# A change to a kernel

A Trainium2 kernel in raw Bass. Each change is traced through the code before it is run; then its result is given, and at the end why.

## The inputs

The reference program's inputs, by name, type and shape:

~~~text
x: float32 [8, 256, 256]
ctx_512: float32 [8, 1601, 64]
L0_xattn_Wq: float32 [2048, 256]
L0_xattn_w_kc_q: float32 [16, 128, 192]
L0_xattn_w_kc_kv: float32 [16, 128, 64]
L0_xattn_W_qr: float32 [16, 192, 64]
L0_xattn_W_kr: float32 [16, 64, 64]
L0_xattn_Wo: float32 [256, 2048]
L0_ffn_W_r: float32 [256, 1]
L0_ffn_b_r: float32 [1]
L0_ffn_W1: float32 [256, 1024]
L0_ffn_b1: float32 [1024]
L0_ffn_W2: float32 [1024, 256]
L0_ffn_b2: float32 [256]
L0_ffn_position_ids: int32 [4, 512]
L0_ffn_cache_position: int32 [512]
L1_xattn_Wq: float32 [256, 256]
L1_xattn_Wkv_expand: float32 [512, 64]
L1_xattn_Wout: float32 [256, 256]
L1_ffn_Wg: float32 [256, 8]
L1_ffn_W1: float32 [8, 256, 352]
L1_ffn_W3: float32 [8, 256, 352]
L1_ffn_W2: float32 [8, 352, 256]
L1_ffn_sw1: float32 [256, 352]
L1_ffn_sw3: float32 [256, 352]
L1_ffn_sw2: float32 [352, 256]
~~~

## The kernel

This version passes the check below. Parts that the changes do not touch are left out, as marked.

~~~python
from contextlib import ExitStack
import numpy as np
import concourse.bass as bass
from concourse import mybir
ALU = mybir.AluOpType
ACT = mybir.ActivationFunctionType
F32 = mybir.dt.float32
F16 = mybir.dt.float16
BF16 = mybir.dt.bfloat16
U32 = mybir.dt.uint32
AX = mybir.AxisListType
P = 128
BF_NP = mybir.dt.np(BF16)
B, S, D = 8, 256, 256
L = 1601
ST = S // P
NT = B * ST
DK = D // P
H0, K0, DC, DCQ, R0 = 16, 128, 64, 192, 64
LT = -(-L // P)
LLAST = L - (LT - 1) * P
HALF = DCQ // 2
# ... lines 23 to 25 left out
REM = HALF - (P - HALF)
# ... lines 27 to 30 left out
SHIFT_ROWS = 16
SHIFT_MUL = 1.0 / (SHIFT_ONE * SHIFT_ROWS)
# ... lines 33 to 56 left out
def phase_prepare(nc, ctx, t, keep):
    def sb(name, shape, dt=F32):
        return ctx.enter_context(nc.sbuf_tensor(name, shape, dt))
# ... lines 60 to 64 left out
    w2p = wqk[:, 0:H0 * DK * DCQ].bitcast(F16).rearrange("p (g q) -> p g q", g=NP0)
    wA = w2p[:, :, 0:8 * P].rearrange("p g (t a k) -> p g t a k", t=2, k=P)
    wR = w2p[:, :, 8 * P:12 * P].rearrange("p g (t a k) -> p g t a k", t=2, k=REM)
# ... lines 68 to 122 left out
    def pieces(h, part):
        g, rows = h // 2, w2[:, h, :].rearrange("p (a k) -> p a k", k=HALF)
        if h % 2 == 0:
            return [(wA[:, g, part, :, 0:HALF], rows)]
        return [(wA[:, g, part, :, HALF:P], rows[:, :, 0:P - HALF]),
                (wR[:, g, part, :, :], rows[:, :, P - HALF:HALF])]
    with nc.Block() as block:
        @block.sync
        def _(sp):
            def load_weights(g):
                heads = slice(4 * g, 4 * g + 4)
# ... lines 134 to 137 left out
            def load_context(b):
# ... lines 139 to 141 left out
                sp.dma_start(kv[0:LLAST, b, LT - 1, :], t["ctx_512"][b, (LT - 1) * P:L, :]).then_inc(in_k[b], 16)
# ... lines 143 to 148 left out
            for j in range(2):
                tiles = slice(j * NT // 2, (j + 1) * NT // 2)
# ... lines 151 to 165 left out
            sp.dma_start(keep["tabB"][:], t["tabB"]).then_inc(keep["in_tab"], 16)
# ... lines 167 to 170 left out
            for i, part in enumerate((xh, xl)):
                sp.dma_start(keep["xb"][:, i], part[:, :, 0:S]).then_inc(keep["in_xb"], 16)
# ... lines 173 to 183 left out
            for e in range(2):
                c0 = e * P
                sp.dma_start(t["m_scr"][:, 0:HALF, c0:c0 + DC].rearrange("g p d -> p g d"),
                             mp[:, :, 0, e, :]).then_inc(m_stored, 16)
                sp.dma_start(t["m_scr"][:, HALF:P, c0 + DC:c0 + 2 * DC].rearrange("g p d -> p g d"),
# ... lines 189 to 197 left out
        def _(pool):
# ... lines 199 to 217 left out
            nc.gpsimd.partition_all_reduce(aall[:], amax[:], P, bass.bass_isa.ReduceOp.max
# ... lines 219 to 300 left out
        def _(act):
# ... lines 302 to 318 left out
            def split(h):
                for out, rows in pieces(h, 0):
                    nc.scalar.activation(out, rows, ACT.Copy, scale=w_scale[:, h:h + 1]).then_inc(w_high, 1)
# ... lines 322 to 363 left out
        def _(dve):
# ... lines 365 to 369 left out
            def top_of(b):
                dve.wait_ge(in_k[b], 32)
                nc.vector.tensor_reduce(amax[:, b:b + 1], kv[:, b], AX.XY, ALU.max,
# ... lines 373 to 379 left out
            def split_rest(h):
                dve.wait_ge(w_high, 3 * (h // 2) + 1 + 2 * (h % 2))
                for (out, rows), (high, _) in zip(pieces(h, 1), pieces(h, 0)):
                    nc.vector.scalar_tensor_tensor(out=out, in0=rows, scalar=w_scale[:, h:h + 1], in1=high,
                                                   op0=ALU.mult, op1=ALU.subtract).then_inc(w_low, 1)
            def turn_context(b):
                half, r = DC // 2, rot[1]
                nc.vector.tensor_tensor(r[:, :, 0:half], kv[:, b, :, half:DC], sink[:, :, 0:half], ALU.mult)
                link(nc.vector.tensor_tensor(r[:, :, half:DC], kv[:, b, :, 0:half], sink[:, :, half:DC], ALU.mult))
# ... lines 389 to 433 left out
            link(nc.vector.tensor_reduce(ktop[:], aall[:], AX.X, ALU.max))
# ... lines 435 to 447 left out
            for b in range(POOL_TURNS + 1, B):
                turn_context(b)
def phase_attention0(nc, ctx, t, keep):
    def sb(name, shape, dt=F32):
        return ctx.enter_context(nc.sbuf_tensor(name, shape, dt))
    def sem(name):
# ... lines 454 to 461 stand in the diff
    kk2 = sb("c_kk2", [P, L], F16)
    kkm = sb("c_kkm", [P, L], F16)
    vb = sb("c_vb", [P, LT, 2 * DC + 1], F16)
    ident16 = keep["ident16"]
    kv, kscale = keep["kv"], keep["kscale"]
    tabA, tabB, w2s, ms, xb = (keep[name] for name in ("tabA", "tabB", "w2s", "ms", "xb"))
    in_tab, in_wA, in_wR, in_m, in_xb = (keep[name] for name in ("in_tab", "in_wA", "in_wR", "in_m", "in_xb"))
    wA = w2s[:, 0:4 * P].bitcast(F16).rearrange("p (t c e k) -> p t c e k", t=2, c=DK, e=2)
    wR = w2s[:, 4 * P:6 * P].bitcast(F16).rearrange("p (t c k) -> p t c k", t=2, c=DK)
    ropeB = sb("c_ropeB", [P, 3, S])
    roped = sb("c_roped", [P, 3, S])
    q1 = [sb(f"c_q1_{i}", [P, S], F16) for i in range(AHEAD)]
    q2 = [sb(f"c_q2_{i}", [P, S], F16) for i in range(AHEAD)]
    prob = [sb(f"c_prob{i}", [P, 4 * S if i < 3 else S]) for i in range(4)]
    rest = [sb(f"c_rest{i}", [P, 4 * S if i < 3 else S], F16) for i in range(4)]
    exp_scale = [sb(f"c_exp_scale{i}", [P, 1]) for i in range(AHEAD)]
    mxp = sb("c_mxp", [P, ST, len(CHUNKS)])
    mcol = sb("c_mcol", [P, ST, 2 * SHIFT_ROWS], F16)
    W = 2 * DC + 1
    acc = [sb(f"c_acc{i}", [P, ST, W]) for i in range(2)]
    psS = [ctx.enter_context(nc.psum_tensor(f"c_psS{i}", [P, 1024], F32)) for i in range(2)]
# ... lines 483 to 493 stand in the diff
    qh_done, ql_done = sem("qh_done"), sem("ql_done")
    mx_full, mx_done, mx_joined, mcol_done = sem("mx_full"), sem("mx_done"), sem("mx_joined"), sem("mcol_done")
    shift_full, shift_done = sem("shift_full"), sem("shift_done")
    s_full, exp_done = sem("s_full"), sem("exp_done")
    rest_done = sem("rest_done")
    pv_done = sem("pv_done")
# ... lines 500 to 506 left out
    in_kkm = [sem(f"in_kkm{c}") for c in range(len(CHUNKS))]
    N = B * H0
    GROUPS = [(0, 4), (4, 8), (8, 12), (12, 13)]
    def head(n):
        return n % H0
    def refill_x(queue, b):
        for i, part in enumerate((xh, xl)):
# ... lines 514 to 520 stand in the diff
            queue.dma_start(part[rows, c0:c1], KK1[rows, bass.ds(b * L + c0, c1 - c0)]).then_inc(in_kk[g], 16)
    def refill_values(queue, b, g):
        lo, hi = GROUPS[g]
        queue.dma_start(vb[:, lo:hi, :], V[:, bass.ds(b, 1), lo:hi, :].rearrange("p o t w -> p (o t) w")
                     ).then_inc(in_v[g], 16)
    with nc.Block() as block:
        @block.sync
        def _(sp):
# ... lines 529 to 538 left out
            for c in range(2, len(CHUNKS)):
                refill_maxima(sp, 0, c)
            for p in range(2):
                sp.wait_ge(qA_full, p + 1)
                load_wA(p + 1)
                sp.wait_ge(qR_full, p + 1)
                load_wR(p + 1)
                sp.wait_ge(qk_full, p + 1)
# ... lines 547 to 558 left out
            def step(n, p, u, last=None, x=None):
                if last is not None and u == 3:
# ... lines 561 to 564 left out
                if u % 2 == 0:
                    sp.wait_ge(qA_full, p + 1)
                    load_wA(p + 1)
                else:
                    sp.wait_ge(qR_full, p + 1)
                    load_wR(p + 1)
# ... lines 571 to 577 stand in the diff
                    refill_scores(sp, last, 0)
                if last is not None and u == 3:
                    sp.wait_ge(pv_done, 4 * n + 5)
                    refill_values(sp, last, 0)
# ... lines 582 to 594 stand in the diff
                    refill_scores(sp, last, 1)
                if last is not None and u == 3:
                    sp.wait_ge(pv_done, 4 * n + 7)
                    refill_values(sp, last, 2)
# ... lines 599 to 605 stand in the diff
            def batch_steps(b, following):
                def four(j, last=None, x=None):
                    for u in range(AHEAD):
                        step(b * H0 + j * AHEAD + u, b * NP0 + j * (AHEAD // 2) + (AHEAD + u) // 2, u, last, x)
                with sp.Fori(0, H0 // AHEAD - 2) as j:
                    four(j)
                four(H0 // AHEAD - 2, x=following)
                four(H0 // AHEAD - 1, last=following)
# ... lines 614 to 621 left out
            for u in range(2):
                sp.wait_ge(sent[u], 16 + 16 * (N // 2))
            sp.wait_ge(in_wA, 16 * (N // 2 + 3))
            sp.wait_ge(in_wR, 16 * (N // 2 + 3))
            for g in range(4):
# ... lines 627 to 676 stand in the diff
                lo, hi = GROUPS[g]
# ... lines 678 to 683 stand in the diff
                    r = P if lo + i < LT - 1 else LLAST
                    mm = pe.matmul(psS[g % 2][0:r, i * S:(i + 1) * S],
                                   src[:, (lo + i) * P:(lo + i) * P + r], mov[slot][:, :],
# ... lines 687 to 699 stand in the diff
                    for st in range(ST):
                        c0 = (i - lo) * S + st * P
                        pe.matmul(psV[:, st * W:(st + 1) * W], high[0:r, c0:c0 + P],
                                  vb[0:r, i, :],
                                  start=(i == 0 and st == 0), stop=False, skip_group_check=True)
                        mm = pe.matmul(psV[:, st * W + DC:(st + 1) * W], rest[g][0:r, c0:c0 + P],
                                       vb[0:r, i, DC:W],
                                       start=False, stop=(i == LT - 1), skip_group_check=True)
                if lo + t1 == hi:
                    mm.then_inc(pv_done, 1)
            def turn_keys(n):
                b, lo, hi = KEYS[n]
                pe.wait_ge(v_low, b + 1)
                if n >= 4:
                    pe.wait_ge(k1_done, n - 3)
                for i in range(lo, hi):
                    r = P if i < LT - 1 else LLAST
                    mm = pe.transpose(psK[n % 4][:, (i - lo) * P:(i - lo) * P + r], V[0:r, b, i, 0:2 * DC],
                                      ident16[0:r, 0:r])
                mm.then_inc(kt_full, 1)
            pe.sem_inc(pv_done, 4)
            q_first(0, 0)
            q_first(0, 1)
            pe.wait_ge(keep["in_ident16"], 16)
            turn_keys(0)
            turn_keys(1)
            q_second(0)
            turn_keys(2)
            turn_keys(3)
            q_lat(0)
# ... lines 730 to 751 stand in the diff
            turn_keys(13)
            pe.wait_ge(mcol_done, 2)
            shift(0)
# ... lines 755 to 815 stand in the diff
                act.wait_ge(qk_full, p + 1)
                for u in range(2):
                    rows = slice(u * DC, (u + 1) * DC)
                    nc.scalar.activation(q1[slot + u][rows, :], psQ[rows, S:2 * S], ACT.Copy).then_inc(qh_done, 1)
            def q_other(p, slot):
                act.wait_ge(qh_done, 4 * p + 2)
                for u in range(2):
                    rows, other = slice(u * DC, (u + 1) * DC), slice((1 - u) * DC, (2 - u) * DC)
                    nc.scalar.activation(q1[slot + u][other, :], q1[slot + u][rows, :], ACT.Copy).then_inc(qh_done, 1)
            def shift_copy(n, slot):
                act.wait_ge(shift_full, n + 1)
                for st in range(ST):
                    last = nc.scalar.activation(q2[slot][0:2 * SHIFT_ROWS, st * P:(st + 1) * P],
                                                shiftT[st * 2 * SHIFT_ROWS:(st + 1) * 2 * SHIFT_ROWS, :], ACT.Copy)
                last.then_inc(shift_done, 1)
            def exp(n, g, slot):
                lo, hi = GROUPS[g]
                r = P if hi < LT else LLAST
                w = (hi - lo) * S
                act.wait_ge(s_full, 4 * n + g + 1)
                act.wait_ge(in_kk[(g + 2) % 4], 32 * ((n + (g + 2) // 4) // H0) + 32)
                act.wait_ge(pv_done, 4 * n + g + 1)
                nc.scalar.activation(prob[g][0:r, 0:w], psS[g % 2][0:r, 0:w], ACT.Exp, bias=keep["ln1024"][0:r, :],
                                     scale=exp_scale[slot][0:r, :]).then_inc(exp_done, 1)
# ... lines 840 to 842 left out
            def keys_copy(n):
                b, lo, hi = KEYS[n]
                w = min(hi * P, L) - lo * P
                act.wait_ge(kt_full, n + 1)
                nc.scalar.activation(KK1[:, b * L + lo * P:b * L + lo * P + w], psK[n % 4][:, 0:w],
                                     ACT.Copy).then_inc(k1_done, 1)
            act.sem_inc(exp_done, 2)
# ... lines 850 to 858 left out
            q_other(0, 0)
# ... lines 860 to 866 left out
                keys_copy(n)
            keys_copy(13)
            shift_copy(0, 0)
            keys_copy(14)
            keys_copy(15)
# ... lines 872 to 902 stand in the diff
            def add_first(p):
                dve.wait_ge(turnA, 3 * p + 3)
                nc.vector.tensor_tensor(roped[:, 0:2, :].rearrange("p e s -> p (e s)"), psQ[:],
                                        ropeB[:, 0:2, :].rearrange("p e s -> p (e s)"), ALU.add).then_inc(ropedA, 1)
            def turn_second(p):
                dve.wait_ge(qR_full, p + 1)
                for e in range(2):
                    rows, other = slice(e * REM, (e + 1) * REM), slice((1 - e) * REM, (2 - e) * REM)
                    nc.vector.tensor_tensor(ropeB[other, 2, :], psQ[rows, 0:S], tabB[rows, 2 * S:3 * S],
                                            ALU.mult).then_inc(turnR, 1)
            def cos_second(p):
                dve.wait_ge(turnR, 3 * p + 2)
                nc.vector.tensor_tensor(psQ[:, 0:S], psQ[:, 0:S], tabA[:, 2 * S:3 * S], ALU.mult).then_inc(turnR, 1)
            def add_second(p):
                dve.wait_ge(turnR, 3 * p + 3)
                nc.vector.tensor_tensor(roped[:, 2, :], psQ[:, 0:S], ropeB[:, 2, :], ALU.add).then_inc(ropedR, 1)
            def q_low(p, slot):
                dve.wait_ge(qh_done, 4 * p + 2)
                for u in range(2):
# ... lines 922 to 940 stand in the diff
                    dve.wait_ge(shift_full, n)
                m = mx.unsqueeze(2).broadcast_to([P, ST, SHIFT_ROWS])
                nc.vector.tensor_scalar(mcol[:, :, 0:SHIFT_ROWS], m, -SHIFT_MUL, None,
                                        ALU.mult).then_inc(mcol_done, 1)
                dve.wait_ge(mcol_done, 2 * n + 1)
                nc.vector.scalar_tensor_tensor(out=mcol[:, :, SHIFT_ROWS:2 * SHIFT_ROWS], in0=m,
                                               scalar=-SHIFT_MUL, in1=mcol[:, :, 0:SHIFT_ROWS],
                                               op0=ALU.mult, op1=ALU.subtract).then_inc(mcol_done, 1)
            def v_rest(b):
                dve.wait_ge(v_high, b + 1)
                nc.vector.scalar_tensor_tensor(out=V[:, b, :, 0:DC], in0=kv[:, b], scalar=kscale[:, 0:1],
                                               in1=V[:, b, :, DC:2 * DC], op0=ALU.mult,
                                               op1=ALU.subtract).then_inc(v_low, 1)
            for slot in range(AHEAD):
                nc.vector.memset(q2[slot][2 * SHIFT_ROWS:DC, :], 0.0).then_inc(zeroed, 1)
# ... lines 956 to 962 stand in the diff
            turn_second(0)
            cos_second(0)
            add_second(0)
            v_rest(2)
            v_rest(3)
# ... lines 968 to 1019 stand in the diff
                lo, hi = GROUPS[g]
                r, w = P if hi < LT else LLAST, (hi - lo) * S
                pool.wait_ge(exp_done, 4 * n + g + 3)
                pool.wait_ge(in_v[g], 16 * (n // H0) + 16)
                high = prob[g][:].bitcast(BF16).rearrange("p (c t) -> p c t", t=2)[:, :, 1]
                nc.gpsimd.tensor_tensor(rest[g][0:r, 0:w], prob[g][0:r, 0:w], high[0:r, 0:w],
                                        ALU.subtract).then_inc(rest_done, 1)
            nc.gpsimd.memset(kk2[0:2 * SHIFT_ROWS, :], SHIFT_ONE).then_inc(filled, 1)
            nc.gpsimd.memset(kk2[2 * SHIFT_ROWS:DC, :], 0.0).then_inc(filled, 1)
# ... lines 1029 to 1032 left out
            with pool.Fori(0, N // AHEAD) as j:
                for u in range(AHEAD):
                    n = AHEAD * j + u
# ... lines 1036 to 1039 left out
def phase_project0(nc, ctx, t, keep, x):
    def sb(name, shape, dt=F32):
        return ctx.enter_context(nc.sbuf_tensor(name, shape, dt))
# ... lines 1043 to 1059 left out
    with nc.Block() as block:
        @block.sync
        def _(sp):
            def load(b, u):
                sp.wait_ge(cs_read, b + 1)
                sp.dma_start(acc[u].rearrange("p h s w -> p h (s w)") if u == 0 else
                             acc[u][:].rearrange("p h s w -> p h (s w)"),
                             t["acc_scr"][bass.ds(b * H0, H0)].rearrange("h p s w -> p h (s w)")
# ... lines 1068 to 1074 left out
        def _(dve):
# ... lines 1076 to 1092 left out
            def add_rows(b):
                dve.wait_ge(in_x, 16)
                for s in range(ST):
                    dve.wait_ge(o_full, 2 * b + s + 3)
                    xt = x[:, bass.ds(2 * b + s, 1), :].rearrange("p o d -> p (o d)")
# ... lines 1098 to 1110 left out
        def _(pe):
# ... lines 1112 to 1115 left out
            with pe.Fori(0, B // 2) as j:
                for u in range(2):
                    b = 2 * j + u
                    pe.wait_ge(cs_ready, b + 1)
                    for s in range(ST):
                        for half in range(2):
                            pe.wait_ge(t_done, 4 * b + 2 * s + half + 1)
                            for g in range(4):
                                h = 2 * (4 * half + g)
                                mm = pe.transpose(psT[2 * s + half][:, g * P:(g + 1) * P],
# ... lines 1126 to 1135 left out
        def _(act):
            act.dma_start(ident[:], t["ident"]).then_inc(in_c, 16)
            act.sem_inc(t_done, 4)
            with act.Fori(0, B // 2) as j:
                for u in range(2):
                    b = 2 * j + u
                    for s in range(ST):
                        for half in range(2):
                            act.wait_ge(t_full, 4 * b + 2 * s + half + 9)
                            if half == 0:
                                act.wait_ge(o_full, 2 * b + s + 1)
                            nc.scalar.activation(
                                cT[s][:, 4 * half:4 * half + 4, :].rearrange("p g c -> p (g c)"),
                                psT[2 * s + half][:], ACT.Copy).then_inc(t_done, 1)
class Norm:
    POOL_TILES = 3
    def __init__(self, nc, ctx, t, x, xn, xT, tag, banks):
        def sb(name, shape, dt=F32):
            return ctx.enter_context(nc.sbuf_tensor(tag + name, shape, dt))
# ... lines 1155 to 1196 left out
    def tensor(self, pe):
        pe.wait_ge(self.in_ident, 16)
        for g in range(NT // 2):
            bank = self.banks[g % len(self.banks)]
# ... lines 1201 to 1206 left out
            for c in range(DK):
                for u in range(2):
                    mm = pe.transpose(bank[:, c * 256 + u * P:c * 256 + (u + 1) * P],
# ... lines 1210 to 1230 left out
def phase_ffn0(nc, ctx, t, x, xn, xT):
    def sb(name, shape, dt=F32):
        return ctx.enter_context(nc.sbuf_tensor("e_" + name, shape, dt))
# ... lines 1234 to 1246 left out
    rows = sb("rows", [P, NT * P])
# ... lines 1248 to 1252 left out
    slot = sb("slot", [P, NT])
# ... lines 1254 to 1271 left out
    with nc.Block() as block:
# ... lines 1273 to 1290 left out
        def _(dve):
# ... lines 1292 to 1303 left out
            for k in range(NB):
                dve.wait_ge(r_full, k + 1)
                nc.vector.tensor_scalar(rows[:, k * 512:(k + 1) * 512], ps[k][:], br[:, 0:1], None,
                                        ALU.add).then_inc(r_done, 1)
            dve.wait_ge(r_done, NB)
            link(nc.vector.tensor_tensor(diag[:], rows[:].rearrange("p (t q) -> p t q", t=NT),
                                         norm.ident[:].unsqueeze(1).broadcast_to([P, NT, P]), ALU.mult))
            link(nc.vector.tensor_reduce(wcol[:], diag[:], AX.X, ALU.add))
            for j in range(NT):
                b = j // ST
                nc.vector.tensor_scalar(le[:, j, :], rows[:, b * S:(b + 1) * S], wcol[:, j:j + 1], None,
# ... lines 1315 to 1323 left out
            link(nc.vector.tensor_tensor(slot[:], ps[5][:, 0:NT], base[:], ALU.add))
            for k in range(SEL_T):
                tiles = slice(k * TPS, (k + 1) * TPS)
                nc.vector.tensor_tensor(pick[:, tiles, :], slot[:, tiles].unsqueeze(2).broadcast_to([P, TPS, P]),
# ... lines 1328 to 1427 left out
def phase_qkv1(nc, ctx, t, x, xn, xT, qT, kT, v, vm):
    def sb(name, shape, dt=F32):
        return ctx.enter_context(nc.sbuf_tensor("f_" + name, shape, dt))
# ... lines 1431 to 1540 left out
def phase_attention1(nc, ctx, t, x, qT, kT, v, vm):
    def sb(name, shape, dt=F32):
        return ctx.enter_context(nc.sbuf_tensor("g_" + name, shape, dt))
# ... lines 1544 to 1561 left out
    psS = [ctx.enter_context(nc.psum_tensor(f"g_psS{i}", [P, 1024], F32)) for i in range(2)]
# ... lines 1563 to 1570 left out
    exp_done = sem("exp_done")
# ... lines 1572 to 1589 left out
    with nc.Block() as block:
        @block.sync
        def _(sp):
# ... lines 1593 to 1597 left out
            def queries(b, u):
                sp.dma_start(q[u][:], qT[:, :, bass.ds(b * S, S)]).then_inc(in_q[u], 16)
# ... lines 1600 to 1608 left out
        def _(pool):
            def keys(b, u):
                for hh in range(HH):
                    ins = nc.gpsimd.tensor_tensor(
                        km[u][:, hh], kT[:, hh:hh + 1, bass.ds(b * S, S)].broadcast_to([P, HALF_H, S]),
                        hmask[:].unsqueeze(2).broadcast_to([P, HALF_H, S]), ALU.mult)
                ins.then_inc(km_ready, 1)
            def values(b, u):
                nc.gpsimd.tensor_copy(
                    vm[u][:].rearrange("p a (h w) -> p a h w", w=VROW)[:, :, :, 0:HD],
                    v[:, bass.ds(b * ST, ST), :].rearrange("p s (a h w) -> p (s a) h w", a=HH, h=NH)
                ).then_inc(vm_ready, 1)
            pool.wait_ge(in_c, 80)
            keys(0, 0)
            values(0, 0)
            with pool.Fori(0, B // 2) as j:
                for u in range(2):
# ... lines 1626 to 1629 left out
                    values(nxt(b), 1 - u)
        @block.tensor
        def _(pe):
            def scores(b, k, u):
                js, w, st = unit(k)
                hh = k // 3
                slot = psS[k % 2]
                if k == 0:
                    pe.wait_ge(in_q[u], 8 * (b - u) + 16)
                    pe.wait_ge(km_ready, b + 1)
                j0, step = js[0], js[1] - js[0]
                for i in range(2):
                    rows = slice(i * 64, (i + 1) * 64)
                    pe.matmul(slot[:, i * 512:(i + 1) * 512], q[u][rows, hh, st * P:(st + 1) * P],
                              km[u][rows, hh, j0:js[-1] + 1:step, 0:w], start=True, stop=True)
                for i in range(2):
                    diag = slot[:, i * 512:(i + 1) * 512].rearrange("p (h k) -> p h k", h=len(js))[:, :, w - P:w]
                    mm = pe.matmul(diag, identb[:], causal[:].unsqueeze(1).broadcast_to([P, len(js), P]),
                                   start=False, stop=True, skip_group_check=True)
                mm.then_inc(s_full, 1)
            def transposes(b, k):
                n = UNITS * b + k
                pe.wait_ge(exp_done, n + 2)
# ... lines 1653 to 1656 left out
            def values(b, k, u):
                js, w, st = unit(k)
                hs = heads(k)
                hh = k // 3
                n = UNITS * b + k
                pe.wait_ge(pt_done, n + 2)
                if k % 3 == 0:
                    pe.wait_ge(o_done, HH * b + hh + 1)
                    if hh == 0:
                        pe.wait_ge(vm_ready, b + 1)
                order = [(h, kt) for kt in range(w // P) for odd in range(2) for h in hs if h % 2 == odd]
                for m, (h, kt) in enumerate(order):
                    c = 2 * HD * (h // 2)
                    i = hs.index(h) * (w // P) + kt
                    mm = pe.matmul(psO[c:c + 2 * HD, st * P:(st + 1) * P],
                                   vm[u][:, kt * HH + hh, h * P + c:h * P + c + 2 * HD],
                                   pT[k % 2][:, i * P:(i + 1) * P],
                                   start=(k % 3 == 0 and m < 4),
                                   stop=(k % 3 != 1 and m >= 4), skip_group_check=True)
                mm.then_inc(pv_done, 1)
# ... lines 1677 to 1702 left out
            def batch(b, u, first=False):
                for k in range(UNITS):
                    pe.wait_ge(exp_done, UNITS * b + k + 1)
# ... lines 1706 to 1728 left out
        def _(act):
            def exps(b, k):
                w, st = unit(k)[1:]
# ... lines 1732 to 1740 left out
                ins.then_inc(exp_done, 1)
# ... lines 1742 to 1746 left out
            act.sem_inc(exp_done, 1)
# ... lines 1748 to 1766 left out
        def _(dve):
            def maxima(b, k):
                n = UNITS * b + k
                dve.wait_ge(s_full, n + 1)
                if not isinstance(n, int) or n >= 2:
                    dve.wait_ge(exp_done, n)
                nh = len(heads(k))
                nc.vector.tensor_reduce(bias[k % 2][:, 0:nh], psS[k % 2][:].rearrange("p (h k) -> p h k", h=nh),
                                        AX.X, ALU.max, negate=True).then_inc(bias_ready, 1)
# ... lines 1776 to 1780 left out
            def reciprocals(b, hh):
                n = HH * b + hh
                dve.wait_ge(exp_done, UNITS * b + 3 * hh + 4)
# ... lines 1784 to 1792 left out
            def add(b):
                dve.wait_ge(p_full, b + 1)
                rows = x[:, bass.ds(b * ST, ST), :]
# ... lines 1796 to 1829 left out
RW = D + 2
FT1 = [(0, 128), (128, 128), (256, 96)]
def phase_moe(nc, ctx, t, x, rows, xT):
    def sb(name, shape, dt=F32):
        return ctx.enter_context(nc.sbuf_tensor("m_" + name, shape, dt))
# ... lines 1835 to 1870 left out
    slot = sb("slot", [P, NT])
# ... lines 1872 to 1874 left out
    psH = [ctx.enter_context(nc.psum_tensor(f"m_psH{i}", [P, 512], F32)) for i in range(4)]
# ... lines 1876 to 1900 left out
    with nc.Block() as block:
        @block.sync
        def _(sp):
# ... lines 1904 to 1915 left out
            def weights(e, u):
# ... lines 1917 to 1974 left out
        def _(pe):
            def hidden(n, a1, a3, moving, part):
                for f in ((0,), (1, 2))[part]:
                    f0, fw = FT1[f]
                    slot = psH[f]
# ... lines 1980 to 2075 left out
        def _(dve):
# ... lines 2077 to 2139 left out
            nc.vector.tensor_copy(s_idx[:], slot[:]).then_inc(idx_ready, 1)
# ... lines 2141 to 2209 left out
def build(nc, t):
    LIVE.clear()
    with ExitStack() as whole:
        def sb(ctx, name, shape, dt=F32):
            return ctx.enter_context(nc.sbuf_tensor(name, shape, dt))
# ... lines 2215 to 2239 left out
        keep["tabB"] = sb(layer0, "c_tabB", [P, 3 * S])
# ... lines 2241 to 2246 left out
        keep["KK1"] = sb(layer0, "KK1", [P, B * L], F16)
# ... lines 2248 to 2251 left out
        rows = sb(whole, "xn_rows", [P, NT, RW])
# ... lines 2253 to 2291 left out
~~~

## The check

Each version is built for the chip and then run in the instruction-level simulator with its race detector on. The run must end, and the outputs must be finite and agree with the reference within bounds. A version can fail by a data race, a semaphore race, a deadlock, NaN or inf, wrong values, a read of memory that it has not written, or a refusal by the build. The simulator fills memory that was never written with NaN and refuses most reads of bytes that still belong to an earlier tile. The race detector takes semaphore waits and drains, with what follows from them, as order. Queue order serves between TensorE's matmuls and transposes, except in the row-tile case below; on another engine it does not order a compute instruction's write after an earlier compute instruction's read, whatever the distance. It also counts as data races, when nothing orders them, two engines on one PSUM bank and 32-partition quadrant, reads included; two matmuls from different row tiles of one tiling mode into one bank and quadrant; and two Pool instructions in which different Q7 cores both read or both write the same 16 partitions, the cores being counted from each operand's start partition. A wait on an engine's compute instruction covers its earlier compute instructions. Most reads of SBUF or PSUM bytes last written under another tensor's name are refused, padding included.

## Change 1, to the kernel above

~~~diff
--- before.py
+++ after.py
@@ -454,8 +454,7 @@
         return new_semaphore(nc, name)
     QL = L // 4
     CHUNKS = [(0, QL), (QL, QL), (2 * QL, QL), (3 * QL, L - 3 * QL)]
-    PASSES = 2 * len(CHUNKS)
-    SPARE = L - 3 * QL
+    PASSES = len(CHUNKS)
     AHEAD = 4
     V, KK1, xh, xl = keep["V"], keep["KK1"], keep["xh"], keep["xl"]
     kk1 = sb("c_kk1", [P, L], F16)
@@ -483,11 +482,11 @@
     psM = ctx.enter_context(nc.psum_tensor("c_psM", [P, 2, 512], F32))
     psQ = ctx.enter_context(nc.psum_tensor("c_psQ", [P, 512], F32))
     psV = ctx.enter_context(nc.psum_tensor("c_psV", [P, 512], F32))
-    psK = [psS[i // 2][:, (i % 2) * 512:(i % 2 + 1) * 512].bitcast(F16) for i in range(4)]
+    psK = [bank.bitcast(F16) for bank in (psS[0][:, 0:512], psS[0][:, 512:1024], psS[1][:, 0:512], psV[:])]
     FIRST = 7
     KEYS = [(b, lo, hi) for b in range(B) for lo, hi in ((0, FIRST), (FIRST, LT))]
-    shiftT = psM[0:ST * 2 * SHIFT_ROWS, 1, SPARE:SPARE + P // 2].bitcast(F16)
-    mx = psM[:, 1, SPARE + P // 2:SPARE + P // 2 + ST]
+    shiftT = psS[1][0:ST * 2 * SHIFT_ROWS, 512:512 + P // 2].bitcast(F16)
+    mx = psS[1][:, 512 + P // 2:512 + P // 2 + ST]
     qA_full, qR_full, qk_full = sem("qA_full"), sem("qR_full"), sem("qk_full")
     turnA, turnR = sem("turnA"), sem("turnR")
     ropedA, ropedR = sem("ropedA"), sem("ropedR")
@@ -514,7 +513,9 @@
             queue.dma_start(xb[:, i], part[:, :, bass.ds(b * S, S)]).then_inc(in_xb, 16)
     def refill_maxima(queue, b, c):
         c0, w = CHUNKS[c]
-        queue.dma_start(kkm[:, c0:c0 + w], KK1[:, bass.ds(b * L + c0, w)]).then_inc(in_kkm[c], 16)
+        for half in range(2):
+            queue.dma_start(kkm[half * DC:(half + 1) * DC, c0:c0 + w],
+                            KK1[DC:P, bass.ds(b * L + c0, w)]).then_inc(in_kkm[c], 16)
     def refill_scores(queue, b, g):
         c0, c1 = GROUPS[g][0] * P, min(GROUPS[g][1] * P, L)
         for part, rows in ((kk1, slice(0, P)), (kk2, slice(DC, P))):
@@ -571,7 +572,7 @@
                     if x is not None and u == 3:
                         refill_x(sp, x)
                 if last is not None and u == 1:
-                    sp.wait_ge(mx_full, PASSES * (n + 2) + 2)
+                    sp.wait_ge(mx_full, PASSES * (n + 2) + 1)
                     refill_maxima(sp, last, 0)
                 if last is not None and u == 2:
                     sp.wait_ge(s_full, 4 * (n + 1) + 1)
@@ -582,13 +583,13 @@
                     sp.wait_ge(pv_done, 4 * n + 6)
                     refill_values(sp, last, 1)
                 if last is not None and u == 1:
-                    sp.wait_ge(mx_full, PASSES * (n + 2) + 4)
+                    sp.wait_ge(mx_full, PASSES * (n + 2) + 2)
                     refill_maxima(sp, last, 1)
                 if u % 2 == 1:
                     sp.wait_ge(qk_full, p + 1)
                     load_m(p + 1)
                 if last is not None and u == 1:
-                    sp.wait_ge(mx_full, PASSES * (n + 2) + 6)
+                    sp.wait_ge(mx_full, PASSES * (n + 2) + 3)
                     refill_maxima(sp, last, 2)
                 if last is not None and u == 2:
                     sp.wait_ge(s_full, 4 * (n + 1) + 2)
@@ -599,7 +600,7 @@
                 sp.wait_ge(pv_drained, n + 2)
                 sp.dma_start(t["acc_scr"][n], acc[u % 2][:]).then_inc(sent[u % 2], 16)
                 if last is not None and u == 1:
-                    sp.wait_ge(mx_full, PASSES * (n + 2) + 8)
+                    sp.wait_ge(mx_full, PASSES * (n + 2) + 4)
                     refill_maxima(sp, last, 3)
                 if last is not None and u == 3:
                     refill_values(sp, last, 3)
@@ -627,50 +628,48 @@
                 sp.wait_ge(in_kk[g], 32 * (B + 1))
                 sp.wait_ge(in_v[g], 16 * (B + 1))
             for c in range(len(CHUNKS)):
-                sp.wait_ge(in_kkm[c], 16 * (B + 1))
+                sp.wait_ge(in_kkm[c], 32 * (B + 1))
             sp.wait_ge(in_xb, 32 * (B + 1))
             sp.wait_ge(in_m, 16 * (N // 2 + 3))
         @block.tensor
         def _(pe):
-            def q_rows(out, weights, maxima_of=None):
+            def q_rows(out, weights):
                 for c in range(DK):
                     for i, (w, x) in enumerate(((0, 0), (0, 1), (1, 0))):
-                        if maxima_of is not None and c == DK - 1 and i == 2:
-                            pe.wait_ge(mcol_done, 2 * maxima_of + 2)
                         mm = pe.matmul(out, weights[:, w, c], xb[:, x, c, :],
                                        start=(c == 0 and i == 0), stop=(c == DK - 1 and i == 2))
                 return mm
-            def q_first(p, e, maxima_of=None):
+            def q_first(p, e):
                 if e == 0:
                     pe.wait_ge(in_xb, 32 * (p // NP0) + 32)
                     pe.wait_ge(in_wA, 16 * (p + 1))
                     if not isinstance(p, int) or p > 0:
                         pe.wait_ge(ql_done, 2 * p)
                         pe.wait_ge(qh_done, 4 * p - 2)
-                mm = q_rows(psQ[:, e * S:(e + 1) * S], wA[:, :, :, e], maxima_of)
+                mm = q_rows(psQ[:, e * S:(e + 1) * S], wA[:, :, :, e])
                 if e == 1:
                     mm.then_inc(qA_full, 1)
-            def q_second(p, maxima_of=None):
+            def q_second(p):
                 pe.wait_ge(in_wR, 16 * (p + 1))
                 pe.wait_ge(ropedA, p + 1)
-                q_rows(psQ[:, 0:S], wR, maxima_of).then_inc(qR_full, 1)
+                q_rows(psQ[:, 0:S], wR).then_inc(qR_full, 1)
             def q_lat(p):
                 pe.wait_ge(ropedR, p + 1)
                 pe.wait_ge(in_m, 16 * (p + 1))
                 for e in range(3):
                     mm = pe.matmul(psQ[:, S:2 * S], ms[:, e, :], roped[:, e, :], start=(e == 0), stop=(e == 2))
                 mm.then_inc(qk_full, 1)
-            def maxima(n, p, k, slot):
-                c, st = divmod(k, ST)
-                if k == 0:
+            def maxima(n, p, c, slot):
+                if c == 0:
                     pe.wait_ge(qh_done, 4 * p + 4)
-                if k == 1 and not (isinstance(n, int) and n == 0):
-                    pe.wait_ge(shift_done, n)
-                if not (isinstance(n, int) and n == 0 and k < ST):
-                    pe.wait_ge(mx_done, PASSES * n + k - 1)
+                if not (isinstance(n, int) and n == 0 and c == 0):
+                    pe.wait_ge(mx_done, PASSES * n + c)
                 c0, w = CHUNKS[c]
-                pe.matmul(psM[:, st, 0:w], q1[slot][:, st * P:(st + 1) * P], kkm[:, c0:c0 + w],
-                          start=True, stop=True).then_inc(mx_full, 1)
+                for st in range(ST):
+                    rows = slice(st * DC, (st + 1) * DC)
+                    mm = pe.matmul(psM[:, st, 0:w], q1[slot][rows, st * P:(st + 1) * P], kkm[rows, c0:c0 + w],
+                                   start=True, stop=True)
+                mm.then_inc(mx_full, 1)
             def shift(n):
                 pe.transpose(shiftT, mcol[:].rearrange("p s r -> p (s r)"), ident16[:]).then_inc(shift_full, 1)
             def scores(n, g, slot, part=None):
@@ -678,6 +677,8 @@
                 k0, k1 = part or (0, 2 * (hi - lo))
                 if k0 == 0:
                     pe.wait_ge(exp_done, 4 * n + g + 1)
+                    if g == 0:
+                        pe.wait_ge(shift_done, n + 1)
                 for k in range(k0, k1):
                     one, i = divmod(k, hi - lo)
                     src, mov = ((kk1, q1), (kk2, q2))[one]
@@ -687,13 +688,15 @@
                                    start=(one == 0 and i % 2 == 0), stop=(one == 1), skip_group_check=True)
                 if k1 == 2 * (hi - lo):
                     mm.then_inc(s_full, 1)
-            def values(n, g, part=None):
+            def values(n, g, part=None, shift_of=None):
                 lo, hi = GROUPS[g]
                 t0, t1 = part or (0, hi - lo)
                 if g == 0:
                     pe.wait_ge(pv_drained, n + 1)
                 if t0 == 0:
                     pe.wait_ge(rest_done, 4 * n + g + 1)
+                if shift_of is not None:
+                    pe.wait_ge(mcol_done, 2 * shift_of + 2)
                 high = prob[g][:].bitcast(BF16).rearrange("p (c t) -> p c t", t=2)[:, :, 1]
                 for i in range(lo + t0, lo + t1):
                     r = P if i < LT - 1 else LLAST
@@ -730,22 +733,18 @@
             turn_keys(4)
             turn_keys(5)
             for c in range(len(CHUNKS)):
-                pe.wait_ge(in_kkm[c], 16)
+                pe.wait_ge(in_kkm[c], 32)
             maxima(0, 0, 0, 0)
-            maxima(0, 0, 1, 0)
             q_first(1, 0)
             q_first(1, 1)
+            maxima(0, 0, 1, 0)
+            turn_keys(6)
+            turn_keys(7)
             maxima(0, 0, 2, 0)
-            turn_keys(6)
+            turn_keys(8)
+            turn_keys(9)
             maxima(0, 0, 3, 0)
-            turn_keys(7)
-            maxima(0, 0, 4, 0)
-            turn_keys(8)
-            maxima(0, 0, 5, 0)
-            turn_keys(9)
-            maxima(0, 0, 6, 0)
             turn_keys(10)
-            maxima(0, 0, 7, 0)
             turn_keys(11)
             q_second(1)
             turn_keys(12)
@@ -755,61 +754,73 @@
             maxima(1, 0, 0, 1)
             turn_keys(14)
             turn_keys(15)
-            maxima(1, 0, 1, 1)
             pe.wait_ge(filled, 2)
             for g in range(4):
                 pe.wait_ge(in_kk[g], 32)
                 pe.wait_ge(in_v[g], 16)
             pe.wait_ge(k1_done, 14)
             scores(0, 0, 0)
+            maxima(1, 0, 1, 1)
+            q_lat(1)
             maxima(1, 0, 2, 1)
-            maxima(1, 0, 3, 1)
-            q_lat(1)
-            maxima(1, 0, 4, 1)
             pe.wait_ge(k1_done, 16)
             scores(0, 1, 0)
-            maxima(1, 0, 5, 1)
-            maxima(1, 0, 6, 1)
-            maxima(1, 0, 7, 1)
-            scores(0, 2, 0, (0, 6))
+            scores(0, 2, 0, (0, 4))
             with pe.Fori(0, N // AHEAD) as j:
                 for u in range(AHEAD):
                     n = AHEAD * j + u
                     p = (AHEAD // 2) * j + (AHEAD + u) // 2
+                    p1 = (AHEAD // 2) * j + (u + 1) // 2
                     p2 = (AHEAD // 2) * j + (u + 2) // 2
                     s1, s2 = (u + 1) % AHEAD, (u + 2) % AHEAD
-                    scores(n, 2, u, (6, 8))
-                    scores(n, 3, u)
-                    values(n, 0, (0, 1))
                     if u % 2 == 0:
+                        maxima(n + 1, p1, 3, s1)
                         q_first(p, 0)
-                    maxima(n + 2, p2, 0, s2)
-                    values(n, 0, (1, 2))
-                    if u % 2 == 0:
-                        q_first(p, 1, maxima_of=n + 1)
+                        scores(n, 2, u, (4, 8))
+                        values(n, 0, (0, 1))
+                        scores(n, 3, u)
+                        maxima(n + 2, p2, 0, s2)
+                        values(n, 0, (1, 2))
+                        values(n, 0, (2, 3), shift_of=n + 1)
+                        shift(n + 1)
+                        q_first(p, 1)
+                        values(n, 0, (3, 4))
+                        values(n, 1, (0, 1))
+                        maxima(n + 2, p2, 1, s2)
+                        values(n, 1, (1, 3))
+                        scores(n + 1, 0, s1)
+                        scores(n + 1, 1, s1, (0, 6))
+                        maxima(n + 2, p2, 2, s2)
+                        values(n, 1, (3, 4))
+                        scores(n + 1, 1, s1, (6, 8))
+                        values(n, 2, (0, 2))
+                        scores(n + 1, 2, s1)
+                        maxima(n + 2, p2, 3, s2)
+                        values(n, 2, (2, 4))
+                        values(n, 3)
                     else:
-                        q_second(p, maxima_of=n + 1)
-                    shift(n + 1)
-                    values(n, 0, (2, 4))
-                    values(n, 1)
-                    maxima(n + 2, p2, 1, s2)
-                    scores(n + 1, 0, s1, (0, 4))
-                    maxima(n + 2, p2, 2, s2)
-                    scores(n + 1, 0, s1, (4, 8))
-                    maxima(n + 2, p2, 3, s2)
-                    scores(n + 1, 1, s1, (0, 2))
-                    values(n, 2, (0, 1))
-                    if u % 2 == 1:
+                        q_second(p)
+                        maxima(n + 2, p2, 0, s2)
+                        values(n, 0, (0, 2))
+                        scores(n, 3, u)
+                        values(n, 0, (2, 3), shift_of=n + 1)
+                        shift(n + 1)
+                        values(n, 0, (3, 4))
+                        values(n, 1, (0, 3))
+                        maxima(n + 2, p2, 1, s2)
+                        values(n, 1, (3, 4))
+                        scores(n + 1, 0, s1)
+                        values(n, 2, (0, 1))
                         q_lat(p)
-                    maxima(n + 2, p2, 4, s2)
-                    scores(n + 1, 1, s1, (2, 6))
-                    maxima(n + 2, p2, 5, s2)
-                    scores(n + 1, 1, s1, (6, 8))
-                    values(n, 2, (1, 4))
-                    maxima(n + 2, p2, 6, s2)
-                    values(n, 3)
-                    scores(n + 1, 2, s1, (0, 6))
-                    maxima(n + 2, p2, 7, s2)
+                        maxima(n + 2, p2, 2, s2)
+                        scores(n + 1, 1, s1, (0, 2))
+                        values(n, 2, (1, 2))
+                        scores(n + 1, 1, s1, (2, 8))
+                        values(n, 2, (2, 3))
+                        scores(n + 1, 2, s1, (0, 2))
+                        values(n, 2, (3, 4))
+                        scores(n + 1, 2, s1, (2, 4))
+                        values(n, 3)
         @block.scalar
         def _(act):
             def q_high(p, slot):
@@ -872,31 +883,37 @@
             exp(0, 0, 0)
             q_high(1, 2)
             exp(0, 1, 0)
+            q_other(1, 2)
+            exp(0, 2, 0)
             with act.Fori(0, N // AHEAD) as j:
                 for u in range(AHEAD):
                     n = AHEAD * j + u
                     if u % 2 == 0:
-                        q_other((AHEAD // 2) * j + (u + 2) // 2, (u + 2) % AHEAD)
-                    exp(n, 2, u)
-                    shift_copy(n + 1, (u + 1) % AHEAD)
-                    exp(n, 3, u)
-                    exp(n + 1, 0, (u + 1) % AHEAD)
-                    if u % 2 == 1:
+                        shift_copy(n + 1, (u + 1) % AHEAD)
+                        exp(n, 3, u)
+                        exp(n + 1, 0, (u + 1) % AHEAD)
+                    else:
+                        exp(n, 3, u)
+                        shift_copy(n + 1, (u + 1) % AHEAD)
+                        exp(n + 1, 0, (u + 1) % AHEAD)
                         q_high((AHEAD // 2) * j + (AHEAD + u) // 2, u - 1)
                     exp(n + 1, 1, (u + 1) % AHEAD)
                     act.wait_ge(pv_done, 4 * n + 8)
                     act.wait_ge(sent[u % 2], 16 * (2 * j + u // 2) + 16)
                     nc.scalar.activation(acc[u % 2][:].rearrange("p s w -> p (s w)"), psV[:, 0:ST * W],
                                          ACT.Copy).then_inc(pv_drained, 1)
+                    if u % 2 == 1:
+                        q_other((AHEAD // 2) * j + (AHEAD + u) // 2, u - 1)
+                    exp(n + 1, 2, (u + 1) % AHEAD)
         @block.vector
         def _(dve):
-            def turn_first(p):
-                dve.wait_ge(qA_full, p + 1)
-                if not isinstance(p, int) or p > 0:
-                    dve.wait_ge(qk_full, p)
-                for e in range(2):
-                    nc.vector.tensor_tensor(ropeB[:, 1 - e, :], psQ[:, e * S:(e + 1) * S],
-                                            tabB[:, e * S:(e + 1) * S], ALU.mult).then_inc(turnA, 1)
+            def turn_first(p, e):
+                if e == 1:
+                    dve.wait_ge(qA_full, p + 1)
+                    if not isinstance(p, int) or p > 0:
+                        dve.wait_ge(qk_full, p)
+                nc.vector.tensor_tensor(ropeB[:, 1 - e, :], psQ[:, e * S:(e + 1) * S],
+                                        tabB[:, e * S:(e + 1) * S], ALU.mult).then_inc(turnA, 1)
             def cos_first(p):
                 dve.wait_ge(turnA, 3 * p + 2)
                 nc.vector.tensor_tensor(psQ[:], psQ[:], tabA[:, 0:2 * S], ALU.mult).then_inc(turnA, 1)
@@ -922,19 +939,17 @@
                     rows = slice(u * DC, (u + 1) * DC)
                     nc.vector.tensor_tensor(q2[slot + u][DC:P, :], psQ[rows, S:2 * S], q1[slot + u][rows, :],
                                             ALU.subtract).then_inc(ql_done, 1)
-            def reduce_max(n, k):
-                c, st = divmod(k, ST)
-                dve.wait_ge(mx_full, PASSES * n + k + 1)
-                if st == 0:
-                    dve.wait_ge(in_kkm[(c + 1) % len(CHUNKS)],
-                                16 * ((n + (c + 1) // len(CHUNKS)) // H0) + 16)
-                nc.vector.tensor_reduce(mxp[:, st, c:c + 1], psM[:, st, 0:CHUNKS[c][1]], AX.X,
-                                        ALU.max).then_inc(mx_done, 1)
+            def reduce_max(n, c):
+                dve.wait_ge(mx_full, PASSES * n + c + 1)
+                dve.wait_ge(in_kkm[(c + 1) % len(CHUNKS)], 32 * ((n + (c + 1) // len(CHUNKS)) // H0) + 32)
+                nc.vector.tensor_reduce(mxp[:, :, c], psM[:, :, 0:CHUNKS[c][1]], AX.X, ALU.max).then_inc(mx_done, 1)
             def scale_of(n, slot):
                 nc.vector.tensor_scalar(exp_scale[slot][:], keep["qk_scale"][:, bass.ds(head(n), 1)], 1.0, None,
                                         ALU.mult).then_inc(mx_joined, 1)
             def join(n):
                 dve.wait_ge(mx_done, PASSES * (n + 1))
+                if not isinstance(n, int) or n > 0:
+                    dve.wait_ge(exp_done, 4 * n)
                 nc.vector.tensor_reduce(mx, mxp[:], AX.X, ALU.max).then_inc(mx_joined, 1)
                 dve.wait_ge(mx_joined, 2 * n + 2)
                 if not isinstance(n, int) or n > 0:
@@ -956,7 +971,8 @@
             v_rest(0)
             dve.wait_ge(zeroed, AHEAD)
             dve.wait_ge(in_tab, 32)
-            turn_first(0)
+            turn_first(0, 1)
+            turn_first(0, 0)
             cos_first(0)
             add_first(0)
             v_rest(1)
@@ -968,52 +984,49 @@
             v_rest(4)
             q_low(0, 0)
             reduce_max(0, 0)
-            reduce_max(0, 1)
-            turn_first(1)
+            turn_first(1, 1)
+            turn_first(1, 0)
             cos_first(1)
             add_first(1)
+            reduce_max(0, 1)
+            v_rest(5)
             reduce_max(0, 2)
+            v_rest(6)
             reduce_max(0, 3)
-            v_rest(5)
-            reduce_max(0, 4)
-            reduce_max(0, 5)
-            v_rest(6)
-            reduce_max(0, 6)
-            reduce_max(0, 7)
-            v_rest(7)
             scale_of(0, 0)
             join(0)
             scale_of(1, 1)
+            v_rest(7)
             turn_second(1)
             cos_second(1)
             add_second(1)
-            for k in range(PASSES):
-                reduce_max(1, k)
+            reduce_max(1, 0)
+            reduce_max(1, 1)
+            reduce_max(1, 2)
             q_low(1, 2)
+            reduce_max(1, 3)
             with dve.Fori(0, N // AHEAD) as j:
                 for u in range(AHEAD):
                     n = AHEAD * j + u
                     p = (AHEAD // 2) * j + (AHEAD + u) // 2
                     join(n + 1)
+                    scale_of(n + 2, (u + 2) % AHEAD)
                     reduce_max(n + 2, 0)
                     if u % 2 == 0:
-                        turn_first(p)
+                        turn_first(p, 1)
+                        reduce_max(n + 2, 1)
+                        turn_first(p, 0)
                         cos_first(p)
+                        reduce_max(n + 2, 2)
+                        add_first(p)
                     else:
                         turn_second(p)
                         cos_second(p)
-                    reduce_max(n + 2, 1)
-                    if u % 2 == 1:
                         add_second(p)
-                    for k in range(2, 6):
-                        reduce_max(n + 2, k)
-                    if u % 2 == 0:
-                        add_first(p)
-                    else:
+                        reduce_max(n + 2, 1)
+                        reduce_max(n + 2, 2)
                         q_low(p, u - 1)
-                    reduce_max(n + 2, 6)
-                    scale_of(n + 2, (u + 2) % AHEAD)
-                    reduce_max(n + 2, 7)
+                    reduce_max(n + 2, 3)
         @block.gpsimd
         def _(pool):
             def rest_of(n, g):
~~~

### Trace

1. The diff, hunk by hunk.
- PASSES goes from 8 to 4; SPARE goes.
- `psK[3]` moves to `psV`; `shiftT` and `mx` move from psM bank 1 to `psS[1]` columns 512:578.
- `refill_maxima` issues two DMAs, each copying `KK1[DC:P]` into one half of `kkm`; `in_kkm` counts in 32s.
- SP waits on `mx_full` become +1, +2, +3, +4.
- `q_rows`, `q_first`, `q_second` lose `maxima_of`; `maxima` becomes two K=64 matmuls, one per row tile, into psM banks 0 and 1.
- `scores` waits `shift_done` at g 0; `values` takes `shift_of`.
- The PE prologue and loop are reordered, with work carried across the step boundary.
- ACT moves `exp(.,2)` and `q_other` to the end of a step, with copies in the prologue.
- DVE: `turn_first(p, e)`, one `reduce_max` per chunk over both banks, an `exp_done` wait in `join`, and a new order.

2. Can the two row tiles of `maxima` collide? st 0 reads rows 0:64 and writes `psM[:, 0]`; st 1 reads rows 64:128 and writes `psM[:, 1]`. The banks differ. The next pass waits `mx_done` at PASSES*n + c, so every earlier reduce is done. The increment is on the second matmul; the Trainium skill (TensorE page) says matmuls complete in program order. No collision.

3. Is the operand meaningful? KK1 rows 64:128 come from `V[..., DC:2*DC]`, the high part, and `q_other` fills the other half of q1. So each row tile forms q times key-high. This is the shift maximum only, and it enters numerator and denominator alike through q2 and `SHIFT_ONE`. Dropping the low part changes the shift slightly. Closed.

4. Is `psS[1]` bank 1 free for `mx` and `shiftT`? `scores(n,1)` fills both banks; `scores(n,3)` has one 256-column block, bank 0 only. `join(n)` waits exp_done 4n. With the initial 2, `exp(n-1,1)` brings the count to 2+4(n-1)+2 = 4n, so its read is complete. `shift_copy(n-1)` is earlier on ACT, so it is covered too. `shift(n)` follows a mcol_done wait of 2n+2, and `scores(n,0)` waits shift_done n+1 before `scores(n,1)` overwrites. No race.

5. Prologue banks: keys 3, 7, 11, 15 use psV, and PE waits k1_done 16 before any `values`. Keys 12 and 13 use psS[0], and k1_done 14 precedes `scores(0,0)`. Key 14 uses psS[1] bank 0, which k1_done 16 covers before `scores(0,1)`. A group of 7 tiles is 896 F16 in a bank of 1024. Closed.

6. mxp and exp_scale: `reduce_max(n+2,0)` overwrites mxp after `join(n+1)` has waited mx_joined 2(n+1)+2. The order stays scale, join, scale, join, so that count means the join. `scale_of(n+2)` follows a join that waited for `exp(n,1)`, so `exp(n-2,3)` has read the slot. Closed.

7. q2 and q1 slots: `q_low(p, 0)` at n=4j+1 overwrites slots 0 and 1. It follows `q_lat(p)` through qh_done and qk_full, and PE issues `scores(n,3,u)` before `q_lat(p)`. Readers of the new q2 come after the join of head 4j+4 on DVE and its mcol_done. `turn_first(p,1)` waits qA_full and the e=0 call follows it; `cos_first` still waits two increments. Closed.

8. A middle trip, n=13 in batch 0: SP waits mx_full 4*15+1, +2, +3, which are `maxima(15, 0..2)` in PE's step 13. The wait for 64 needs `maxima(15,3)`, issued at the start of PE's step 14 as `maxima(n + 1, p1, 3, s1)`, with p1=7. That needs mx_done 63, from `reduce_max(15,2)`, whose in_kkm[3] count of 32 is already there. No cycle in mid-run. `reduce_max(15,3)` waits in_kkm[0] for 64, which SP supplied earlier in step 13.

9. Middle trip for the exps: `exp(n+1,0)` needs `scores(n+1,0)`, which needs exp_done 4n+5 from `exp(n,2)`, issued at the end of the previous ACT step. For even n, `scores(n,2,u,(4,8))` sits near the start of the same PE step and needs nothing later from ACT. ACT waiting in `exp(n,2)` at the end of an odd step is therefore released by PE's next step. The question is what releases it when there is no next step.

10. Last trip, n=127, u=3, odd branch. PE issues `maxima(129)` passes 0, 1, 2 only. Pass 3 of a head started in an odd step is issued only by `maxima(n + 1, p1, 3, s1)` in the following even step. The loop is `pe.Fori(0, N // AHEAD)`, with N=128, and the very next line after its body is `@block.scalar`. There is no epilogue.

11. Count of mx_full. The prologue gives 4 for head 0 and 3 for head 1, which is 7. An even step gives 1+4=5 and an odd step 3, so 64 pairs give 512. The total is 519. DVE at n=127 ends unconditionally with `reduce_max(n + 2, 3)`, which executes `dve.wait_ge(mx_full, PASSES * n + c + 1)` with n=129, c=3: 516+3+1 = 520. It is never reached, so DVE waits for ever.

12. Does the same happen to scores? The prologue finishes `scores(0,0)` and `scores(0,1)`: 2 increments of s_full, since part (0,4) does not meet `k1 == 2 * (hi - lo)`. An even step finishes (n,2), (n,3), (n+1,0), (n+1,1), (n+1,2): 5. An odd step finishes (n,3), (n+1,0), (n+1,1): 3, because its `scores(n + 1, 2, ...)` stops at part (2,4). The total is 2+512 = 514. ACT at n=127 ends with `exp(n + 1, 2, ...)`, waiting s_full for 4*128+2+1 = 515. It is never reached either.

13. Could hidden increments fill these? The first waits, mx_full 1 for `reduce_max(0,0)` and s_full 1 for `exp(0,0)`, assume a zero start, and the visible increments match them exactly. In the old loop PE completed all eight passes of head n+2 within step n, and `exp(n, 2, u)` ran in step n after `scores(n, 2, u, (6, 8))`, so its last step balanced. The new one leaves two waits with no producer.

14. Other operands: the reduce reads [P, 2, w] over two banks, which the Trainium skill (advanced details) allows, and writes `mxp[:, :, c]`, shape [P, 2]. The `kkm` DMAs are plain SBUF copies of 64 partitions. The final in_kkm total is 32*9, matching `32 * (B + 1)`. Nothing is refused by these.

15. Weighing: the moved banks, slots and carried work are ordered throughout the steady state, and no race was found ahead of the end. The software pipeline now carries one maxima pass and half a scores group over an odd-to-even boundary, while DVE and ACT consume them inside the last odd step. Both counts fall short by one, 519 against 520 and 514 against 515, on every schedule. The forecast is that attention 0 runs nearly to its end and then stops with DVE and ACT waiting.

Verdict before the run: it deadlocks (chance of passing: 4 in 100).

### Result

The version deadlocked.

~~~text
DeadlockException: Deadlock detected!
simulate(): machine quiescent with 5 timeline(s) still parked — deadlock:
  The program has branches, so an instruction said to be still to come may never run.
  Core 0: DVE is stuck at I-7334 (FusedRegOps, just before kernel.py:945): mx_full (Sem168) is 519 and must be >= 520. Everything found on this core that adds to it has run; PE I-2277 (Matmult, kernel.py:670) is the last in program order.
  Core 0: ACT is stuck at I-7314 (FusedRegOps, just before kernel.py:849): s_full (Sem174) is 514 and must be >= 515. Everything found on this core that adds to it has run; PE I-2290 (Matmult, kernel.py:686) is the last in program order.
  Core 0: PE is stuck at I-3148 (EventSemaphore): barrier_Pool_Activation_PE_DVE_SP_release (Sem97) is 0 and must be >= 1. PL I-3155 (EventSemaphore) would add 4, but comes 1 instruction after I-3154, where PL is stuck; 7 more instructions would add to it.
  Core 0: SP is stuck at I-3152 (EventSemaphore, just before kernel.py:1078): barrier_Pool_Activation_PE_DVE_SP_release (Sem97) is 0 and must be >= 1. PL I-3155 (EventSemaphore) would add 4, but comes 1 instruction after I-3154, where PL is stuck; 7 more instructions would add to it.
  Core 0: PL is stuck at I-3154 (EventSemaphore): barrier_Pool_Activation_PE_DVE_SP_gather (Sem96) is 2 and must be >= 4. SP I-3560 (Drain, just before kernel.py:1187) would add 1, but comes 15 instructions after I-3152, where SP is stuck; 29 more instructions would add to it.
~~~

## Trying a fix

Steps 10 to 12 found it: `mx_full` 519 against 520 is `reduce_max(129, 3)`; `s_full` 514 against 515 is `exp(128, 2)`. Pool, PE and SP are parked only at the barrier. PE needs an epilogue issuing the carried maxima pass and the remaining scores half.

~~~diff
--- before.py
+++ after.py
@@ -822,4 +822,6 @@
                         scores(n + 1, 2, s1, (2, 4))
                         values(n, 3)
+            maxima(N + 1, N // 2, 3, 1)
+            scores(N, 2, 0, (4, 8))
         @block.scalar
         def _(act):
~~~

The epilogue raises `mx_full` to 520 and `s_full` to 515. Its only wait, `mx_done` 519, is met by `reduce_max(129, 2)`. The released `reduce_max` needs `in_kkm[0]` at 288, and `exp` needs `in_kk[0]` at 288 and `pv_done` at 515, of which 516 arrive. The parked waits should clear. What remains is a race or a value fault that the deadlock hid in left-out lines or the cross-step order. Chance of passing: 80 in 100.

The patched version passed the check.

The run confirms that the two carried PE calls cure the deadlock; the patched version was not run on a chip. Nothing of the change is given up: the epilogue adds work for heads 128 and 129, whose outputs nothing stores, but no further wait between steps. The try's "PE needs an epilogue" is too narrow: moving or guarding the consumers on ACT and DVE would balance the counts too. Neither added line was tested alone.

## Why change 1 failed

A wait for a count is met only if enough increments are issued over prologue, loop and epilogue together; this follows from the counts in the code. Before the change each step of PE issued by its end all that ACT and DVE took in that step, so the last step needed no successor. The change leaves pass 3 of `maxima` out of odd steps. It also moves `exp(n + 1, 2, ...)` into ACT's step n, while PE, which before the change finished that group only in step n + 1, still does so when n is odd.

A chip would hang too: these are semaphore waits with no producer, which the Trainium skill (Debugging Trainium Hangs) lists as an unsatisfiable set.

The trace in hindsight. The forecast was right, and steps 10 to 12 decided it. Step 9 raised the right question, what releases ACT when no next step comes.

Step 13's doubt about left-out increments is settled by the message, which finds every adder already run. The patched version keeps the moved banks, the row tiles and the two-bank reduce, and passes the check.

To carry over. When a software-pipelined loop is changed so that one engine finishes a pass or group only in the following step, or another takes it a step earlier, total the producer's increments over prologue, all trips and epilogue, and compare with each consumer's last wait, in the final trip or after it.
